# Graph attention layer over destination-sorted edges with normalization and residual

A Trainium2 kernel in Tile, and a series of changes to it. Each change is traced through the code, then its result is given.

Node rows are normalized, multiplied by `wcat` on TensorE and stored in the DRAM `table`, from which GpSimd gathers one row per edge; the first four quads gather `x` instead and are converted on the fly. Edges go in groups of 511, four groups to a quad and a few quads to a super. For each quad `logits` and `add_sources` build attention logits in `U`, for each super `softmax` scans the per-destination maxima, and `sums` adds weighted rows per destination with one-hot matmuls into `acc`, carrying row `WIN` from one group to the next. Generators are interleaved step by step by `together` under `tc.manual_schedule()`, and Tile's slots and semaphores order the engines. `checked` verifies in small steps that the edges are sorted and fit the windows, and sets `flag` for the fallback `tile_any_order`.

## The inputs

The reference program's inputs, by name, type and shape:

~~~text
x: float32 [12500, 128]
src: int32 [200000]
dst: int32 [200000]
edge_attr_64: float32 [200000, 64]
L0_gnn_W_node: float32 [128, 128]
L0_gnn_W_edge: float32 [128, 64]
L0_gnn_a: float32 [4, 96]
~~~

## The kernel

This version passes the check below.

~~~python
from contextlib import ExitStack
import concourse.bass as bass
import concourse.tile as tile
from concourse import mybir
from concourse.masks import make_identity
from concourse._compat import with_exitstack
F32 = mybir.dt.float32
BF16 = mybir.dt.bfloat16
I32 = mybir.dt.int32
AF = mybir.ActivationFunctionType
OP = mybir.AluOpType
AX = mybir.AxisListType
P = 128
H, HD = 4, 32
HW = HD + 1
D = H * HD
EPS = 1e-5
SLOPE = 0.2
LN2 = 0.6931471805599453
R_CNT, R_SRC, ROW = H * HW, H * HW + 1, H * HW + 5
J = 4
GE = J * P
NE = GE - 1
WIN = 96
QG = 4
SBG = 16
PIECES = 3
SIDE = PIECES * H
NODE_T = 9
RAW = 4
SETS = max(NODE_T, QG * J)
PAD = 1 << 20
def blocks(total, step):
    return [(i, min(step, total - i)) for i in range(0, total, step)]
@with_exitstack
def kernel_body(
    ctx: ExitStack,
    tc: tile.TileContext,
    x: bass.AP,
    src: bass.AP,
    src_by_edge: bass.AP,
    dst: bass.AP,
    dst_by_edge: bass.AP,
    dst_rows: bass.AP,
    dst_ends: bass.AP,
    edge_t: bass.AP,
    w_node: bass.AP,
    w_node_t: bass.AP,
    w_edge2: bass.AP,
    a_cols: bass.AP,
    out: bass.AP,
    N: int,
    E: int,
):
    nc = tc.nc
    NP = x.shape[0]
    G = dst_rows.shape[0]
    NT = NP // P
    assert NT * P == NP >= N + WIN and x.shape[1] == D == P
    consts = ctx.enter_context(tc.tile_pool(name="consts", bufs=1))
    dram = ctx.enter_context(tc.tile_pool(name="dram", bufs=1, space=bass.MemoryType.DRAM))
    table = dram.tile([NP, ROW], F32, name="table")
    side = dram.tile([NP, SIDE], BF16, name="side")
    ident = consts.tile([P, P], F32, name="ident")
    make_identity(nc, ident)
    eps = consts.tile([P, 1], F32, name="eps")
    nc.vector.memset(eps, EPS)
    part = consts.tile([P, 1], F32, name="part")
    nc.gpsimd.iota(part, pattern=[[0, 1]], base=0, channel_multiplier=1,
                   allow_small_or_imprecise_dtypes=True)
    lane = consts.tile([P, WIN], F32, name="lane")
    nc.gpsimd.iota(lane, pattern=[[1, WIN]], base=0, channel_multiplier=0,
                   allow_small_or_imprecise_dtypes=True)
    ones = consts.tile([P, P], F32, name="ones")
    nc.vector.memset(ones, 1.0)
    srci = consts.tile([P, G, J], I32, name="srci")
    slot = consts.tile([P, G, J], F32, name="slot")
    node_at = consts.tile([P, G], F32, name="node_at")
    is_last = consts.tile([P, G, J], BF16, name="is_last")
    base = consts.tile([1, G], I32, name="base")
    cont = consts.tile([1, G], F32, name="cont")
    thru = consts.tile([1, G], F32, name="thru")
    flag = consts.tile([1, 1], I32, name="flag")
    quads = blocks(G, QG)
    nq = len(quads)
    raw = RAW
    assert raw == 4 <= nq
    g_raw = sum(quads[raw - 1])
    gath = ctx.enter_context(tc.tile_pool(name="gath", bufs=8))
    GA = {}
    def gather(q, rows, width):
        g0, m = quads[q]
        ga = GA[q] = gath.tile([P, QG, J, ROW], F32, name="ga")
        for i in range(m):
            n = -(-min(E - (g0 + i) * NE + 1, GE) // P)
            if n < J:
                nc.vector.memset(ga[:, i, n:, :], 0.0)
            for j in range(n):
                nc.gpsimd.indirect_dma_start(
                    out=ga[:, i, j, 0:width], out_offset=None, in_=rows,
                    in_offset=bass.IndirectOffsetOnAxis(ap=srci[:, g0 + i, j:j + 1], axis=0))
    def together(*steps):
        steps = list(steps)
        while steps:
            steps = [st for st in steps if next(st, steps) is not steps]
    by_tile = lambda d, t0, T: d.rearrange("(p t) c -> p t c", p=P)[:, t0:t0 + T, :]
    with tc.manual_schedule():
        nc.sync.dma_start(srci[:, :g_raw], src_by_edge[:, :g_raw])
        for q in range(raw):
            gather(q, x, D)
        wcat = consts.tile([P, ROW], F32, name="wcat")
        heads_of = lambda t: t[:, 0:H * HW].rearrange("p (h w) -> p h w", w=HW)
        wblk = consts.tile([P, 2 * H], F32, name="wblk")
        with tc.tile_pool(name="prep", bufs=1) as prep, tc.tile_pool(
            name="prep_ps", bufs=1, space=bass.MemoryType.PSUM
        ) as prep_ps:
            wn = prep.tile([P, D], F32, name="wn")
            nc.scalar.dma_start(wn, w_node)
            we = prep.tile([P, P], F32, name="we")
            nc.scalar.dma_start(we, w_edge2)
            ab = prep.tile([P, 3, H], F32, name="ab")
            nc.scalar.dma_start(ab, a_cols)
            nc.vector.memset(wcat, 0.0)
            nc.scalar.dma_start(heads_of(wcat)[:, :, 0:HD],
                                w_node_t.rearrange("p (h d) -> p h d", d=HD))
            ws_ps = prep_ps.tile([P, 2, H], F32, name="ws_ps")
            nc.tensor.matmul(ws_ps, wn, ab[:, 0:2, :], start=True, stop=True)
            we_ps = prep_ps.tile([P, H], F32, name="we_ps")
            nc.tensor.matmul(we_ps, we, ab[:, 2, :], start=True, stop=True)
            nc.vector.tensor_copy(wcat[:, R_SRC:R_SRC + H], ws_ps[:, 0, :])
            nc.vector.tensor_copy(heads_of(wcat)[:, :, HD], ws_ps[:, 1, :])
            nc.vector.memset(wblk, 0.0)
            half = P // 2
            nc.vector.tensor_copy(wblk[0:half, 0:H], we_ps[0:half, :])
            nc.vector.tensor_copy(wblk[half:P, H:2 * H], we_ps[half:P, :])
        def statistics(pool, rows, T):
            assert nc.vector.BN_STATS_DIM == 6
            stats = pool.tile([P, SETS, 6], F32, name="stats")
            for t in range(T):
                nc.vector.bn_stats(stats[:, t, :], rows[:, t, :])
                if t % 3 == 2 or t == T - 1:
                    yield
            two = stats[:, :T, :].rearrange("p t (o k) -> p t o k", k=3)
            both = pool.tile([P, SETS, 2], F32, name="both")
            nc.vector.tensor_tensor(both[:, :T, :], two[:, :, 0, 1:3], two[:, :, 1, 1:3], op=OP.add)
            apart = pool.tile([P, SETS], F32, name="apart")
            nc.vector.tensor_tensor(apart[:, :T], two[:, :, 0, 1], two[:, :, 1, 1], op=OP.subtract)
            nc.vector.scalar_tensor_tensor(apart[:, :T], apart[:, :T], D / 4, apart[:, :T],
                                           op0=OP.mult, op1=OP.mult)
            nc.vector.tensor_tensor(apart[:, :T], apart[:, :T], both[:, :T, 1], op=OP.add)
            rstd = pool.tile([P, SETS], F32, name="rstd")
            nc.scalar.activation(rstd[:, :T], apart[:, :T], AF.Sqrt, bias=eps, scale=1 / D)
            nc.vector.reciprocal(rstd[:, :T], rstd[:, :T])
            shift = pool.tile([P, SETS], F32, name="shift")
            nc.vector.scalar_tensor_tensor(shift[:, :T], both[:, :T, 0], -0.5, rstd[:, :T],
                                           op0=OP.mult, op1=OP.mult)
            return rstd, shift
        def scaled(to, rows, T, rstd, shift):
            for t in range(T):
                nc.scalar.activation(to[:, t, :], rows[:, t, :], AF.Relu,
                                     bias=shift[:, t:t + 1], scale=rstd[:, t:t + 1])
                if t % 3 == 2 or t == T - 1:
                    yield
        RAWS = {}
        def gathered_inputs(q):
            return GA[q][:, :quads[q][1]].rearrange("p g j r -> p (g j) r")[:, :, 0:D]
        def raw_statistics(pool, q):
            RAWS[q] = yield from statistics(pool, gathered_inputs(q), quads[q][1] * J)
        def raw_scaled(q):
            rows = gathered_inputs(q)
            yield from scaled(rows, rows, quads[q][1] * J, *RAWS.pop(q))
        def several(n, *steps):
            k = 0
            for st in steps:
                for _ in st:
                    k += 1
                    if k % n == 0:
                        yield
        def converted(q, psum, turn_pool, copy):
            ga = GA[q]
            m = quads[q][1]
            made = []
            def turned_over(i):
                hT_ps = psum.tile([P, 512], F32, name="acc")
                hT_ps = hT_ps.rearrange("p (j e) -> p j e", j=J)
                for j in range(J):
                    nc.tensor.transpose(hT_ps[:, j, :], ga[:, i, j, 0:D], ident)
                hT = turn_pool.tile([P, J, P], F32, name="hT_e", bufs=2)
                copy(hT, hT_ps)
                made.append(hT)
            turned_over(0)
            for i in range(m):
                yield
                if i + 1 < m:
                    turned_over(i + 1)
                for k in range(J // 2):
                    row_ps = psum.tile([P, 512], F32, name="acc")
                    row_ps = row_ps.rearrange("p (j e) -> p j e", j=2)
                    for j in range(2):
                        nc.tensor.matmul(row_ps[:, j, :ROW], made[i][:, 2 * k + j, :],
                                         wcat, start=True, stop=True)
                    nc.scalar.copy(ga[:, i, 2 * k:2 * k + 2, :], row_ps[:, :, :ROW])
            rows = ga[:, :m].rearrange("p g j r -> p (g j) r")
            nc.scalar.copy(
                rows[:, :, 0:H * HW].rearrange("p t (h w) -> p t h w", w=HW)[:, :, :, HD],
                ones[:, 0:1].unsqueeze(2).to_broadcast([P, m * J, H]))
            nc.scalar.copy(rows[:, :, R_CNT], ones[:, 0:m * J])
            yield
        stay = ctx.enter_context(tc.tile_pool(name="stay", bufs=1))
        raw_pool = ctx.enter_context(tc.tile_pool(name="raw", bufs=2))
        load = ctx.enter_context(tc.tile_pool(name="load", bufs=3))
        EA, DB, PW = {}, {}, {}
        first = stay.tile([1, G], F32, name="first")
        last = stay.tile([1, G], F32, name="last")
        def fetch_edges(q):
            g0, m = quads[q]
            ea = EA[q] = load.tile([P, QG, 2, P], F32, name="ea")
            nc.sync.dma_start(ea[:, :m], edge_t[:, g0:g0 + m])
            db = DB[q] = load.tile([WIN, QG, GE], I32, name="db", bufs=2)
            nc.sync.dma_start(db[:, :m, :], dst.rearrange("(g e) -> g e", e=GE)[g0:g0 + m]
                              .unsqueeze(0).to_broadcast([WIN, m, GE]))
        with tc.tile_pool(name="node", bufs=2) as node, tc.tile_pool(
            name="node_ps", bufs=2, space=bass.MemoryType.PSUM
        ) as node_ps, tc.tile_pool(name="index", bufs=1) as index, tc.tile_pool(
            name="index_ps", bufs=1, space=bass.MemoryType.PSUM
        ) as index_ps:
            di = index.tile([P, G, J], I32, name="di")
            ends_i = index.tile([1, 2, G], I32, name="ends_i")
            nc.scalar.dma_start(ends_i, dst_ends)
            nc.scalar.dma_start(di, dst_by_edge)
            nc.scalar.dma_start(srci[:, g_raw:], src_by_edge[:, g_raw:])
            def indexed():
                own = index.tile([1, G], F32, name="own")
                nc.vector.tensor_copy(own, ends_i[:, 0, :])
                nc.vector.tensor_copy(last, ends_i[:, 1, :])
                nc.vector.tensor_copy(first, own)
                nc.vector.memset(first[:, 0:1], 0.0)
                yield
                nc.vector.tensor_copy(base, first)
                nc.vector.memset(cont[:, 0:1], 0.0)
                nc.vector.tensor_tensor(cont[:, 1:G], own[:, 1:G], last[:, 0:G - 1],
                                        op=OP.is_equal)
                yield
                nc.vector.tensor_tensor(thru, own, last, op=OP.is_equal)
                nc.vector.tensor_tensor(thru, thru, cont, op=OP.mult)
                wide_ps = []
                for k, of in enumerate((first, last)):
                    w = index_ps.tile([P, G], F32, name=f"wide{k}")
                    nc.tensor.matmul(w, ones[0:1, :], of, start=True, stop=True)
                    wide_ps.append(w)
                yield
                nc.vector.tensor_scalar(node_at, wide_ps[0], part, None, op0=OP.add)
                yield
                nc.vector.tensor_tensor(slot, di, wide_ps[0].unsqueeze(2).to_broadcast([P, G, J]),
                                        op=OP.subtract)
                yield
                nc.vector.tensor_tensor(is_last, di,
                                        wide_ps[1].unsqueeze(2).to_broadcast([P, G, J]),
                                        op=OP.is_equal)
                yield
                nc.vector.tensor_scalar(slot[0:1, :, 0], cont, -1.0, None, op0=OP.add)
                nc.vector.tensor_copy(is_last[0:1, :, 0], thru)
                yield
            ends = [3, 6]
            sizes = ends + [n for _, n in blocks(NT - 2 * sum(ends), NODE_T)] + ends[::-1]
            sets = [(sum(sizes[:k]), T) for k, T in enumerate(sizes)]
            assert NT > 2 * sum(ends)
            XT, HN, MV = {}, {}, {}
            tgt = node.tile([P, NT, H], F32, name="tgt", bufs=1)
            def load_nodes(b):
                if b < len(sets):
                    t0, T = sets[b]
                    XT[b] = node.tile([P, NODE_T, D], F32, name="xt", bufs=5)
                    nc.sync.dma_start(XT[b][:, :T, :], by_tile(x, t0, T))
            def node_statistics(b):
                if b < len(sets):
                    MV[b] = yield from statistics(node, XT[b], sets[b][1])
            def node_scaled(b):
                if b < len(sets):
                    HN[b] = node.tile([P, NODE_T, D], F32, name="hn", bufs=2)
                    yield from scaled(HN[b], XT.pop(b), sets[b][1], *MV.pop(b))
            waiting = []
            def turn_nodes(b, t1, m, row):
                hT_ps = node_ps.tile([P, 512], F32, name="hT_ps")
                hT_ps = hT_ps[:, 0:3 * P].rearrange("p (t e) -> p t e", e=P)
                for t in range(m):
                    nc.tensor.transpose(hT_ps[:, t, :], HN[b][:, t1 + t, :], ident)
                hT = node.tile([P, 3, P], F32, name="hT")
                nc.vector.tensor_copy(hT[:, :m, :], hT_ps[:, :m, :])
                waiting.append((b, t1, m, hT, row))
            def node_values():
                b, t1, m, hT, row = waiting.pop(0)
                row_ps = node_ps.tile([P, 512], F32, name="row_ps")
                row_ps = row_ps[:, 0:3 * 160].rearrange("p (t r) -> p t r", r=160)
                for t in range(m):
                    nc.tensor.matmul(row_ps[:, t, :ROW], hT[:, t, :], wcat, start=True, stop=True)
                nc.scalar.copy(row[:, t1:t1 + m, :], row_ps[:, :m, :ROW])
                t0, T = sets[b]
                if t1 + m < T:
                    return
                one = row[:, :T, 0:H * HW].rearrange("p t (h w) -> p t h w", w=HW)[:, :, :, HD]
                nc.vector.tensor_copy(tgt[:, t0:t0 + T, :], one)
                nc.vector.memset(one, 1.0)
                nc.vector.memset(row[:, :T, R_CNT:R_CNT + 1], 1.0)
                nc.sync.dma_start(by_tile(table, t0, T), row[:, :T, :])
            def pieces():
                tp = node.tile([P, NT, PIECES, H], BF16, name="tp", bufs=1)
                for k in range(PIECES):
                    nc.vector.tensor_copy(tp[:, :, k, :], tgt)
                    if k < PIECES - 1:
                        nc.vector.tensor_tensor(tgt, tgt, tp[:, :, k, :], op=OP.subtract)
                nc.sync.dma_start(side.rearrange("(p t) c -> p (t c)", p=P),
                                  tp.rearrange("p t k h -> p (t k h)"))
            for b in range(4):
                load_nodes(b)
            together(node_statistics(0))
            together(node_statistics(1), node_scaled(0))
            index_steps = indexed()
            norm_raw = several(1, raw_statistics(raw_pool, 0), raw_scaled(0))
            for b, (t0, T) in enumerate(sets):
                load_nodes(b + 4)
                if b >= len(sets) - 3 and b - len(sets) + 3 < min(2, nq):
                    fetch_edges(b - len(sets) + 3)
                row = node.tile([P, NODE_T, ROW], F32, name="row")
                later = node_statistics(b + 2)
                soon = node_scaled(b + 1)
                for t1, m in blocks(T, 3):
                    turn_nodes(b, t1, m, row)
                    if len(waiting) > 1:
                        node_values()
                    next(later, None)
                    next(soon, None)
                    if 4 <= b < 8:
                        next(index_steps, None)
                    if b >= len(sets) - 5:
                        next(norm_raw, None)
                together(later, soon)
            node_values()
            pieces()
            together(index_steps)
            together(norm_raw)
    per = SBG // QG
    ends = [2, 2], [3, 3, 2, 2, 2, 2]
    amid = max(nq - sum(ends[0]) - sum(ends[1]), 0)
    supers = []
    for m in ends[0] + [n for _, n in blocks(amid, per)] + ends[1]:
        q0 = sum(supers[-1]) if supers else 0
        supers += [(q0, min(m, nq - q0))] if q0 < nq else []
    of_quad = {q: s for s, (q0, m) in enumerate(supers) for q in range(q0, q0 + m)}
    assert sorted(of_quad) == list(range(nq))
    with tc.tile_pool(name="work", bufs=2) as work, \
            tc.tile_pool(name="turned", bufs=1) as turned, \
            tc.tile_pool(name="ps", bufs=1, space=bass.MemoryType.PSUM) as ps:
        XW, LG, AT, U, DR = {}, {}, {}, {}, {}
        const_ps = ps.tile([P, WIN + G + QG * H], F32, name="const_ps")
        lane_ps, node_ps = const_ps[:, 0:WIN], const_ps[:, WIN:WIN + G]
        share_ps = const_ps[0:WIN, WIN + G:].rearrange("p (g h) -> p g h", h=H)
        nc.vector.tensor_copy(lane_ps, lane)
        nc.vector.tensor_copy(node_ps, node_at)
        tops = consts.tile([1, H, len(supers) + 1], F32, name="tops")
        nc.vector.memset(tops, 0.0)
        def groups(s):
            q0, m = supers[s]
            g0 = quads[q0][0]
            return g0, quads[q0 + m - 1][0] + quads[q0 + m - 1][1] - g0
        def window(g):
            return nc.values_load(
                base[0:1, g:g + 1], engines=[mybir.EngineType.SP], min_val=0, max_val=N - 1,
                skip_runtime_bounds_check_because="a destination, which is a node")
        def fetch_windows(q):
            g0, m = quads[q]
            pw = PW[q] = load.tile([WIN, QG, SIDE], BF16, name="pw")
            xw = XW[q] = work.tile([WIN, QG, D], F32, name="xw", bufs=8)
            at = [window(g0 + i) for i in range(m)]
            for i in range(m):
                nc.sync.dma_start(pw[:, i, :], side[bass.ds(at[i], WIN), :])
            for i in range(m):
                nc.sync.dma_start(xw[:, i, :], x[bass.ds(at[i], WIN), :])
        def fetch(q):
            if q not in EA:
                fetch_edges(q)
            fetch_windows(q)
            if q not in GA:
                gather(q, table, ROW)
        def fetch_rows(s):
            g0, m = groups(s)
            dr = DR[s] = turned.tile([SBG * H, NE + 2], I32, name="dr", bufs=2)
            nc.sync.dma_start(dr[0:H * m, :],
                              dst_rows[g0:g0 + m, :].unsqueeze(0).to_broadcast([H, m, NE + 2]))
        def open_logits(q):
            if q == supers[of_quad[q]][0]:
                fetch_rows(of_quad[q])
            if q + 2 < nq:
                fetch(q + 2)
            AT[q] = work.tile([WIN, QG, GE], BF16, name="at")
            LG[q] = ps.tile([P, QG, J, PIECES, H], F32, name="lg")
        def logits(q, i):
            g0, m = quads[q]
            if i >= m:
                return
            ea, db, at, lg = EA[q], DB[q], AT[q], LG[q]
            sw = PW[q][:, i, :]
            nc.vector.tensor_tensor(
                at[:, i, :], node_ps[0:WIN, g0 + i:g0 + i + 1].to_broadcast([WIN, GE]), db[:, i, :],
                op=OP.is_equal)
            for w in range(2):
                for j in (2 * w, 2 * w + 1):
                    nc.tensor.matmul(lg[:, i, j].rearrange("p k h -> p (k h)"),
                                     at[:, i, j * P:(j + 1) * P], sw,
                                     start=i + j == 0, stop=False, skip_group_check=True)
                nc.tensor.matmul(lg[:, i, 2 * w:2 * w + 2, 0, :], ea[:, i, w, :], wblk,
                                 start=False, stop=True, skip_group_check=True)
        def add_sources(q):
            s = of_quad[q]
            g0, m = quads[q]
            s0, sm = groups(s)
            if s not in U:
                U[s] = turned.tile([P, J, SBG * H], F32, name="U", bufs=2)
            u = U[s][:, :, 0:sm * H].rearrange("p j (h g) -> p g j h", h=H)[:, g0 - s0:g0 - s0 + m]
            st = work.tile([P, QG, J, H], F32, name="st")
            nc.vector.tensor_reduce(st[:, :m], LG[q][:, :m].rearrange("p g j k h -> p g j h k"),
                                    AX.X, OP.add)
            nc.vector.tensor_tensor(u, st[:, :m], GA[q][:, :m, :, R_SRC:R_SRC + H], op=OP.add)
            for kept in (EA, DB, PW, AT, LG):
                del kept[q]
        class acc_pool:
            @staticmethod
            def tile(shape, dtype, name):
                return ps.tile(shape, dtype, name=name, bufs=3)
        XS = {}
        def softmax(s):
            g0, m = groups(s)
            u = U.pop(s)
            R = m * H
            dr = DR.pop(s)
            kp = turned.tile([SBG * H, GE + 1], F32, name="kp")
            nc.vector.tensor_tensor(kp[:R, 1:GE], dr[:R, 1:NE + 1], dr[:R, 0:NE], op=OP.is_equal)
            nc.vector.memset(kp[:R, GE:GE + 1], 0.0)
            same, same_next = kp[:R, 1:GE], kp[:R, 2:GE + 1]
            t_ps = ps.tile([SBG * H, GE], F32, name="t_ps")
            for j in range(J):
                nc.tensor.transpose(t_ps[:R, j * P:(j + 1) * P], u[:, j, :R], ident)
            low = turned.tile([SBG * H, NE], F32, name="low")
            nc.scalar.mul(low[:R], t_ps[:R, 1:GE], SLOPE)
            yield
            att = t_ps[:R, 1:GE]
            nc.vector.tensor_tensor(att, att, low[:R], op=OP.max)
            run = turned.tile([SBG * H, GE], F32, name="run")
            nc.vector.memset(run[:R, 0:1], 0.0)
            run_e = run[:R, 1:GE]
            nc.vector.tensor_tensor_scan(run_e, same, att, initial=0.0, op0=OP.mult, op1=OP.max)
            ex_ps = ps.tile([P, 2 * J * SBG * H], F32, name="ex_ps", bufs=2)
            other = ex_ps[:, J * SBG * H:]
            row_ps = other[0:1, 0:R]
            nc.tensor.matmul(row_ps, run[:R, GE - 1:GE], ident[:R, :R], start=True, stop=True)
            yield
            ends = turned.tile([1, H, SBG + 1], F32, name="ends")
            nc.vector.tensor_copy(ends[:, :, 0], tops[:, :, s])
            for h in range(H):
                nc.vector.tensor_tensor_scan(ends[:, h, 1:m + 1], thru[:, g0:g0 + m],
                                             row_ps[:, h * m:(h + 1) * m], initial=tops[:, h, s:s + 1],
                                             op0=OP.mult, op1=OP.max)
            nc.vector.tensor_copy(tops[:, :, s + 1], ends[:, :, m])
            into = turned.tile([1, SBG * H], F32, name="into")
            nc.vector.tensor_tensor(into[:, :R].rearrange("o (h g) -> o h g", h=H), ends[:, :, 0:m],
                                    cont[:, g0:g0 + m].unsqueeze(1).to_broadcast([1, H, m]), op=OP.mult)
            col_ps = other[0:R, 0:1]
            nc.tensor.matmul(col_ps, into[:, :R], ones[0:1, 0:1], start=True, stop=True)
            yield
            col = turned.tile([SBG * H, 1], F32, name="col")
            nc.vector.tensor_copy(col[:R], col_ps)
            nc.vector.tensor_tensor_scan(run_e, same, att, initial=col[:R], op0=OP.mult, op1=OP.max)
            top = turned.tile([SBG * H, NE], F32, name="top")
            half = NE // 2
            nc.vector.tensor_tensor_scan(top[:R, half:][:, ::-1], same_next[:, half:][:, ::-1],
                                         run_e[:, half:][:, ::-1], initial=0.0,
                                         op0=OP.mult, op1=OP.max)
            nc.vector.tensor_tensor_scan(top[:R, 0:half][:, ::-1], same_next[:, 0:half][:, ::-1],
                                         run_e[:, 0:half][:, ::-1], initial=top[:R, half:half + 1],
                                         op0=OP.mult, op1=OP.max)
            ex = turned.tile([SBG * H, GE], F32, name="ex")
            nc.vector.memset(ex[:R, 0:1], 0.0)
            nc.vector.tensor_tensor(ex[:R, 1:GE], att, top[:R], op=OP.subtract)
            nc.scalar.activation(ex[:R, 1:GE], ex[:R, 1:GE], AF.Exp)
            fac = turned.tile([SBG * H, 1], F32, name="fac")
            nc.scalar.activation(fac[:R], top[:R, 0:1], AF.Exp, bias=col[:R], scale=-1.0)
            nc.vector.scalar_tensor_tensor(run_e, same_next, 0.0, top[:R],
                                           op0=OP.is_equal, op1=OP.mult)
            diag = turned.tile([SBG * H, SBG * H], F32, name="diag")
            nc.vector.tensor_scalar(diag[:R, :R], ident[:R, :R], fac[:R], None, op0=OP.mult)
            yield
            for j in range(J):
                nc.tensor.transpose(ex_ps[:, j * SBG * H:j * SBG * H + R], ex[:R, j * P:(j + 1) * P],
                                    ident[:R, :R])
            other = acc_pool.tile([P, 512], F32, name="acc")
            fac_ps = other[:, 0:R]
            nc.tensor.matmul(fac_ps, ones[:R, :], diag[:R, :R], start=True, stop=True)
            facs = turned.tile([P, SBG * H], F32, name="facs", bufs=2)
            nc.scalar.copy(facs[:, :R], fac_ps)
            top_ps = other[:, 512 - J * SBG * H:].rearrange("p (j r) -> p j r", j=J)[:, :, 0:R]
            for j in range(J):
                nc.tensor.transpose(top_ps[:, j, :], run[:R, j * P:(j + 1) * P], ident[:R, :R])
            xs = turned.tile([P, J, SBG * H], F32, name="xs", bufs=2)
            nc.scalar.copy(xs[:, :, 0:R], top_ps)
            XS[s] = ex_ps[:, 0:J * SBG * H].rearrange("p (j r) -> p j r", j=J), xs, facs
            yield
        begun = []
        state = {}
        def complete():
            division = state.pop("division", None)
            if begun:
                complete_group(*begun.pop())
            if division:
                divide(*division)
        def complete_group(q, i, ga, hot, pt, acc, fc):
            g0, m = quads[q]
            g = g0 + i
            if g:
                before = state["before"]
                nc.vector.tensor_tensor(
                    ga[0:1, i, 0, 0:H * HW].rearrange("p (h w) -> p h w", w=HW),
                    before[WIN:WIN + 1, 0:H * HW].rearrange("p (h w) -> p h w", w=HW),
                    fc.unsqueeze(2).to_broadcast([1, H, HW]), op=OP.mult)
                nc.scalar.copy(ga[0:1, i, 0, R_CNT:R_CNT + 1], before[WIN:WIN + 1, R_CNT:R_CNT + 1])
            nc.tensor.matmul(acc, hot[:, i, 0, :], ga[:, i, 0, :], start=False, stop=True)
            nc.scalar.copy(pt[:, i, :], acc)
            state["before"] = pt[:, i, :]
            if i == m - 1 or q == nq - 1:
                lo = i if q == nq - 1 else 0
                den = work.tile([WIN, QG, H], F32, name="den")
                nc.scalar.activation(den[:, lo:i + 1, :], pt[0:WIN, lo:i + 1, R_SRC:R_SRC + H],
                                     AF.Exp, scale=-1.0)
                state["division"] = q, pt, den, lo, i + 1
        def sums(q):
            g0, m = quads[q]
            s = of_quad[q]
            s0, sm = groups(s)
            ga = GA.pop(q)
            heads = lambda t: t[:, :, 0:sm * H].rearrange("p j (h g) -> p j h g", h=H)
            ex, xs, facs = XS[s]
            fc = facs[WIN:WIN + 1, 0:sm * H].rearrange("p (h g) -> p h g", h=H)
            pt = work.tile([WIN + 1, QG, ROW], F32, name="pt", bufs=3)
            hot = work.tile([P, QG, J, WIN + 1], F32, name="hot")
            nc.scalar.copy(hot[:, :m, :, WIN], is_last[:, g0:g0 + m, :])
            for i in range(m):
                nc.scalar.copy(ga[:, i, :, R_SRC:R_SRC + H], heads(xs)[:, :, :, g0 - s0 + i])
            for i in range(m):
                g = g0 + i
                val = ga[:, i, :, 0:H * HW].rearrange("p j (h w) -> p j h w", w=HW)
                nc.vector.tensor_tensor(
                    val, val, heads(ex)[:, :, :, g - s0].unsqueeze(3).to_broadcast([P, J, H, HW]),
                    op=OP.mult)
                nc.vector.tensor_tensor(
                    hot[:, i, :, 0:WIN], lane_ps.unsqueeze(1).to_broadcast([P, J, WIN]),
                    slot[:, g, :].unsqueeze(2).to_broadcast([P, J, WIN]), op=OP.is_equal)
                acc = ps.tile([P, 512], F32, name="acc", bufs=3)[0:WIN + 1, 0:ROW]
                for j in range(1, J):
                    nc.tensor.matmul(acc, hot[:, i, j, :], ga[:, i, j, :], start=j == 1, stop=False)
                complete()
                begun.append((q, i, ga, hot, pt, acc, fc[:, :, g - s0]))
                yield
        def divide(q, pt, den, lo, hi):
            n = hi - lo
            xw = XW[q][:, lo:hi]
            pt = pt[0:WIN, lo:hi]
            den = den[:, lo:hi]
            others = work.tile([WIN, QG], F32, name="others")
            nc.vector.tensor_scalar(others[:, :n], pt[:, :, R_CNT], -1.0, float(E),
                                    op0=OP.mult, op1=OP.add)
            nc.vector.tensor_tensor(den, den, others[:, :n].unsqueeze(2).to_broadcast([WIN, n, H]),
                                    op=OP.mult)
            val = pt[:, :, 0:H * HW].rearrange("p g (h w) -> p g h w", w=HW)
            nc.vector.tensor_tensor(den, den, val[:, :, :, HD], op=OP.add)
            nc.vector.reciprocal(share_ps[:, :n, :], den)
            res = work.tile([WIN, QG, D], F32, name="res")
            nc.vector.tensor_tensor(
                res[:, :n, :].rearrange("p g (h d) -> p g h d", d=HD), val[:, :, :, 0:HD],
                share_ps[:, :n, :].unsqueeze(3).to_broadcast([WIN, n, H, HD]), op=OP.mult)
            nc.vector.tensor_tensor(res[:, :n, :], res[:, :n, :], xw, op=OP.add)
            for i in range(n):
                nc.sync.dma_start(out[bass.ds(window(quads[q][0] + lo + i), WIN), :], res[:, i, :])
        def all_logits(q):
            flush()
            open_logits(q)
            for i in range(QG):
                logits(q, i)
                yield
            state["logits"] = q
        def flush():
            if "logits" in state:
                add_sources(state.pop("logits"))
        def late(q, copy=nc.scalar.copy):
            return [converted(q, acc_pool, work, copy)]
        def normed(q):
            return several(2, raw_statistics(raw_pool, q), raw_scaled(q))
        def checked():
            bad = turned.tile([1, 2, G], F32, name="bad")
            nc.vector.tensor_tensor(bad[:, 0, :], last, first, op=OP.subtract)
            yield
            nc.vector.tensor_scalar(bad[:, 0, :], bad[:, 0, :], float(WIN - 1), None, op0=OP.is_gt)
            yield
            nc.vector.tensor_tensor(bad[:, 1, 1:G], first[:, 1:G], first[:, 0:G - 1],
                                    op=OP.subtract)
            yield
            nc.vector.tensor_scalar(bad[:, 1, 1:G], bad[:, 1, 1:G], float(WIN), None, op0=OP.is_gt)
            nc.vector.tensor_scalar(bad[:, 1, 0:1], first[:, G - 1:G], float(N - WIN), None,
                                    op0=OP.is_lt)
            yield
            fell = turned.tile([P, -(-G // P)], F32, name="fell")
            nc.vector.memset(fell, 0.0)
            for k, (g0, n) in enumerate(blocks(G, P)):
                rows = turned.tile([P, NE + 1], I32, name="rows")
                nc.scalar.dma_start(rows[:n], dst_rows[g0:g0 + n, 0:NE + 1])
                falls = turned.tile([P, NE], F32, name="falls")
                yield
                nc.vector.tensor_tensor(falls[:n], rows[:n, 1:NE + 1], rows[:n, 0:NE], op=OP.is_lt)
                yield
                nc.vector.tensor_reduce(fell[:n, k:k + 1], falls[:n], AX.X, OP.max)
                yield
            fell_ps = acc_pool.tile([P, 512], F32, name="acc")[0:1, 0:fell.shape[1]]
            nc.tensor.matmul(fell_ps, ones[:, 0:1], fell, start=True, stop=True)
            worst = turned.tile([1, 3], F32, name="worst")
            nc.vector.tensor_reduce(worst[:, 1:2], fell_ps, AX.X, OP.max)
            yield
            nc.vector.tensor_reduce(worst[:, 0:1], bad.rearrange("o b g -> o (b g)"), AX.X, OP.max)
            yield
            nc.vector.tensor_tensor(worst[:, 2:3], worst[:, 0:1], worst[:, 1:2], op=OP.add)
            nc.vector.tensor_scalar(worst[:, 2:3], worst[:, 2:3], 0.5, None, op0=OP.is_gt)
            nc.vector.tensor_copy(flag, worst[:, 2:3])
            yield
        def softmax_next(s):
            flush()
            yield from softmax(s)
        with tc.manual_schedule():
            for q in range(min(2, nq)):
                fetch(q)
            on_vector = nc.vector.tensor_copy
            together(*late(0, on_vector), normed(1))
            together(*late(1, on_vector), all_logits(0), normed(2))
            for q in range(1, supers[0][1]):
                together(all_logits(q), raw_statistics(raw_pool, 3))
            check_steps = checked()
            for s, (q0, m) in enumerate(supers):
                ahead = list(range(q0 + m, sum(supers[s + 1]))) if s + 1 < len(supers) else []
                now, ahead = ahead[:1], ahead[1:]
                together(*([sums(q0 - 1)] if s else late(2) + [raw_scaled(3)]),
                         *map(all_logits, now), softmax_next(s))
                for k in range(m - 1):
                    now, ahead = ahead[:1], ahead[1:]
                    together(sums(q0 + k), *map(all_logits, now))
                    if s > 4:
                        next(check_steps, None)
                for a in ahead:
                    together(all_logits(a))
                if not s:
                    complete()
                    together(*late(3))
            flush()
            together(sums(nq - 1))
            complete()
            complete()
            together(check_steps)
            redo = nc.values_load(flag[0:1, 0:1], min_val=0, max_val=1)
    with tc.If(redo > 0):
        tile_any_order(tc, x, src, dst, edge_t, table, side, wblk, ident, part, out, by_tile, E)
@with_exitstack
def tile_any_order(ctx, tc, x, src, dst, edge_t, table, side, wblk, ident, part, out, by_tile, E):
    nc = tc.nc
    NP, EP = x.shape[0], src.shape[0]
    NT = NP // P
    pool = ctx.enter_context(tc.tile_pool(name="any", bufs=1))
    psum = ctx.enter_context(tc.tile_pool(name="any_ps", bufs=1, space=bass.MemoryType.PSUM))
    dram = ctx.enter_context(tc.tile_pool(name="any_dram", bufs=1, space=bass.MemoryType.DRAM))
    states = dram.tile([NP + P, ROW], F32, name="states")
    zero = pool.tile([P, 9, ROW], F32, name="zero")
    nc.vector.memset(zero, 0.0)
    for t0, T in blocks(NT, 9):
        nc.sync.dma_start(by_tile(states[0:NP], t0, T), zero[:, :T, :])
    nc.sync.dma_start(states[NP:NP + P, :], zero[:, 0, :])
    trash = pool.tile([P, 1], F32, name="trash")
    nc.vector.tensor_scalar(trash, part, float(NP), None, op0=OP.add)
    mid = pool.tile([P, 1], F32, name="mid")
    nc.vector.memset(mid, 63.0 * LN2)
    power = pool.tile([P, 1], F32, name="power")
    nc.scalar.activation(power, part, AF.Exp, bias=mid, scale=-LN2)
    bound = pool.tile([P, 1], F32, name="bound")
    nc.vector.tensor_scalar(bound, power, 2.5, None, op0=OP.mult)
    pairs = edge_t.rearrange("k g w p -> k (g w) p")
    src_c = src.rearrange("(c p o) -> c p o", p=P, o=1)
    dst_c = dst.rearrange("(c p o) -> c p o", p=P, o=1)
    with tc.For_i(0, EP // (2 * P), 1) as pair:
        eT = pool.tile([P, 1, P], F32, name="any_eT")
        nc.sync.dma_start(eT, pairs[:, bass.ds(pair, 1), :])
        lg = psum.tile([P, 2, H], F32, name="any_lg")
        nc.tensor.matmul(lg, eT[:, 0, :], wblk, start=True, stop=True)
        for c in range(2):
            si = pool.tile([P, 1], I32, name="any_si")
            di = pool.tile([P, 1], I32, name="any_di")
            nc.sync.dma_start(si, src_c[bass.ds(pair * 2 + c, 1)].rearrange("c p o -> (c p) o"))
            nc.sync.dma_start(di, dst_c[bass.ds(pair * 2 + c, 1)].rearrange("c p o -> (c p) o"))
            dfl = pool.tile([P, 1], F32, name="any_df")
            nc.vector.tensor_scalar(dfl, di, float(NP - 1), None, op0=OP.min)
            nc.vector.tensor_copy(di, dfl)
            ga = pool.tile([P, ROW], F32, name="any_ga")
            tg = pool.tile([P, SIDE], BF16, name="any_tg")
            st = pool.tile([P, ROW], F32, name="any_st")
            for o, i, ix in ((ga, table, si), (tg, side, di),
                             (st, states[0:NP], di)):
                nc.gpsimd.indirect_dma_start(
                    out=o, out_offset=None, in_=i,
                    in_offset=bass.IndirectOffsetOnAxis(ap=ix[:, 0:1], axis=0))
            dT = psum.tile([P, P], F32, name="any_dT")
            nc.tensor.transpose(dT, dfl.to_broadcast([P, P]), ident)
            same = pool.tile([P, P], F32, name="any_same")
            nc.vector.tensor_tensor(same, dT, dfl.to_broadcast([P, P]), op=OP.is_equal)
            att = pool.tile([P, H], F32, name="any_att")
            nc.vector.tensor_tensor(att, lg[:, c, :], ga[:, R_SRC:R_SRC + H], op=OP.add)
            for k in range(PIECES):
                nc.vector.tensor_tensor(att, att, tg[:, k * H:(k + 1) * H],
                                        op=OP.add)
            nc.vector.scalar_tensor_tensor(att, att, SLOPE, att, op0=OP.mult, op1=OP.max)
            aT = psum.tile([P, H, P], F32, name="any_aT")
            for h in range(H):
                nc.tensor.transpose(aT[:, h, :], att[:, h:h + 1].to_broadcast([P, P]), ident)
            masked = pool.tile([P, H, P], F32, name="any_masked")
            nc.vector.tensor_tensor(masked, aT, same.unsqueeze(1).to_broadcast([P, H, P]), op=OP.mult)
            top = pool.tile([P, H], F32, name="any_top")
            nc.vector.tensor_reduce(top, masked, AX.X, OP.max)
            old = st[:, R_SRC:R_SRC + H]
            nc.vector.tensor_tensor(top, top, old, op=OP.max)
            ex = pool.tile([P, 2, H], F32, name="any_ex")
            nc.vector.tensor_tensor(ex[:, 0, :], att, top, op=OP.subtract)
            nc.vector.tensor_tensor(ex[:, 1, :], old, top, op=OP.subtract)
            nc.scalar.activation(ex, ex, AF.Exp)
            val = ga[:, 0:H * HW].rearrange("p (h w) -> p h w", w=HW)
            nc.vector.tensor_tensor(val, val, ex[:, 0, :].unsqueeze(2).to_broadcast([P, H, HW]),
                                    op=OP.mult)
            nc.vector.tensor_copy(ga[:, R_SRC:R_SRC + 1], power)
            sums = psum.tile([P, ROW], F32, name="any_sums")
            nc.tensor.matmul(sums[:, 0:R_SRC + 1], same, ga[:, 0:R_SRC + 1], start=True, stop=True)
            acc = st[:, 0:H * HW].rearrange("p (h w) -> p h w", w=HW)
            nc.vector.tensor_tensor(acc, acc, ex[:, 1, :].unsqueeze(2).to_broadcast([P, H, HW]),
                                    op=OP.mult)
            nc.vector.tensor_tensor(st[:, 0:R_SRC], st[:, 0:R_SRC], sums[:, 0:R_SRC], op=OP.add)
            nc.vector.tensor_copy(old, top)
            late = pool.tile([P, 2], F32, name="any_late")
            nc.vector.tensor_tensor(late[:, 0:1], dfl, trash, op=OP.subtract)
            nc.vector.scalar_tensor_tensor(late[:, 1:2], sums[:, R_SRC:R_SRC + 1], bound,
                                           late[:, 0:1], op0=OP.is_lt, op1=OP.mult)
            ati = pool.tile([P, 1], I32, name="any_ati")
            nc.vector.tensor_tensor(ati, late[:, 1:2], trash, op=OP.add)
            nc.gpsimd.indirect_dma_start(
                out=states, out_offset=bass.IndirectOffsetOnAxis(ap=ati[:, 0:1], axis=0),
                in_=st, in_offset=None)
    for t0, T in blocks(NT, 9):
        tab = pool.tile([P, 9, ROW], F32, name="any_tab")
        nc.sync.dma_start(tab[:, :T, :], by_tile(states[0:NP], t0, T))
        xt = pool.tile([P, 9, D], F32, name="any_xt")
        nc.sync.dma_start(xt[:, :T, :], by_tile(x, t0, T))
        others = pool.tile([P, 9], F32, name="any_others")
        nc.vector.tensor_scalar(others[:, :T], tab[:, :T, R_CNT], -1.0, float(E),
                                op0=OP.mult, op1=OP.add)
        den = pool.tile([P, 9, H], F32, name="any_den")
        nc.scalar.activation(den[:, :T, :], tab[:, :T, R_SRC:R_SRC + H], AF.Exp, scale=-1.0)
        nc.vector.tensor_tensor(den[:, :T, :], den[:, :T, :],
                                others[:, :T].unsqueeze(2).to_broadcast([P, T, H]), op=OP.mult)
        val = tab[:, :T, 0:H * HW].rearrange("p t (h w) -> p t h w", w=HW)
        nc.vector.tensor_tensor(den[:, :T, :], den[:, :T, :], val[:, :, :, HD], op=OP.add)
        nc.vector.reciprocal(den[:, :T, :], den[:, :T, :])
        res = pool.tile([P, 9, D], F32, name="any_res")
        nc.vector.tensor_tensor(
            res[:, :T, :].rearrange("p t (h d) -> p t h d", d=HD), val[:, :, :, 0:HD],
            den[:, :T, :].unsqueeze(3).to_broadcast([P, T, H, HD]), op=OP.mult)
        nc.vector.tensor_tensor(res[:, :T, :], res[:, :T, :], xt[:, :T, :], op=OP.add)
        nc.sync.dma_start(by_tile(out, t0, T), res[:, :T, :])
_INS = ['x', 'src', 'dst', 'edge_attr_64', 'L0_gnn_W_node', 'L0_gnn_W_edge', 'L0_gnn_a']
def laid_out(x, src, dst, edge, w_node, w_edge, a):
    import numpy as np
    N, E = x.shape[0], src.shape[0]
    G = -(-E // NE)
    NP = -(-(N + WIN) // P) * P
    fill = G * NE - E
    def grouped(v, pad):
        v = np.concatenate([v, np.full((fill, *v.shape[1:]), pad, v.dtype)])
        v = v.reshape(G, NE, *v.shape[1:])
        return np.concatenate([np.full((G, 1, *v.shape[2:]), pad, v.dtype), v], 1)
    by_edge = lambda v: np.ascontiguousarray(v.reshape(G, J, P).transpose(2, 0, 1))
    minus = np.full(1, -1, dst.dtype)
    places = grouped(dst, PAD)
    before = np.concatenate([minus, places[:-1, -1]])
    after = np.concatenate([places[1:, 1], minus])
    ends = np.stack([places[:, 1], np.concatenate([places[:-1, -1], dst[-1:]])])
    sources = grouped(src, 0)
    et = grouped(edge, 0).reshape(G, 2, 2, P, edge.shape[1]).transpose(2, 4, 0, 1, 3)
    et = et.reshape(P, G, 2, P)
    cols = np.zeros((D, 3, H), a.dtype)
    for h in range(H):
        cols[h * HD:(h + 1) * HD, :, h] = a[h].reshape(3, HD).T
    return {
        "x": np.concatenate([x, np.zeros((NP - N, D), x.dtype)]),
        "src": sources.reshape(-1),
        "src_by_edge": by_edge(sources),
        "dst": places.reshape(-1),
        "dst_by_edge": by_edge(places),
        "dst_rows": np.concatenate([before[:, None], places[:, 1:], after[:, None]], 1),
        "dst_ends": ends[None],
        "edge_t": et,
        "w_node": w_node,
        "w_node_t": w_node.T,
        "w_edge2": np.concatenate([w_edge, w_edge], 1),
        "a_cols": cols,
    }
def kernel(**inputs):
    import numpy as _np
    import concourse.bacc as _bacc
    import concourse.tile as _tile
    from concourse import mybir as _mybir
    from concourse.bass_utils import run_bass_kernel_spmd as _run
    nc = _bacc.Bacc("TRN2", target_bir_lowering=False, num_devices=1)
    arrays, args = {}, []
    for name, v in laid_out(*[_np.asarray(inputs[n]) for n in _INS]).items():
        v = _np.ascontiguousarray(v)
        arrays[f"in_{name}_dram"] = v
        args.append(nc.dram_tensor(f"in_{name}_dram", v.shape, _mybir.dt.from_np(v.dtype), kind="ExternalInput").ap())
    N, E = inputs["x"].shape[0], inputs["src"].shape[0]
    args.append(nc.dram_tensor("out_0_dram", arrays["in_x_dram"].shape, _mybir.dt.float32, kind="ExternalOutput").ap())
    with _tile.TileContext(nc) as tc:
        kernel_body(tc, *args, N, E)
    r = _run(nc, [arrays], core_ids=[0])
    return r.results[0]["out_0_dram"][:N]
~~~

## The check

Each version is built for the chip and then run in the instruction-level simulator with its race detector on. The run must end, and the outputs must be finite and agree with the reference within bounds. A version can fail by a data race (a PSUM bank conflict among them), a semaphore race, a deadlock, NaN or inf, wrong values, a read of memory that it has not written, or a refusal by the build. The simulator fills memory that was never written with NaN and refuses most reads of bytes that still belong to an earlier tile. Tile gives a tile its slot at its first write; tiles of one tag take their slots in the order in which the code first writes them, while other ready work may be reordered; a deadlock over slots is found when the kernel is built.

## Change 1, to the kernel above

~~~diff
--- before.py
+++ after.py
@@ -611,7 +611,7 @@
             for k, (g0, n) in enumerate(blocks(G, P)):
                 rows = turned.tile([P, NE + 1], I32, name="rows")
                 nc.scalar.dma_start(rows[:n], dst_rows[g0:g0 + n, 0:NE + 1])
-                falls = turned.tile([P, NE], F32, name="falls")
+                falls = turned.tile([P, NE], F32, name="low")
                 yield
                 nc.vector.tensor_tensor(falls[:n], rows[:n, 1:NE + 1], rows[:n, 0:NE], op=OP.is_lt)
                 yield
~~~

The change creates `falls` in `checked` under the name `low`, so that it shares the single `turned` slot of that tag with the `low` tile of `softmax`. Two things are to be checked: whether no `low` of `softmax` is first written between the `is_lt` write of `falls` and its `tensor_reduce`, and whether the shared slot covers the partitions and columns of both tiles.

`checked` advances by one `yield` per `next(check_steps, None)`, and a super with `s > 4` makes `m - 1` such calls: three in the four-quad supers of `blocks(amid, per)`, which 5 and 6 are from 38 quads on. Call 5 creates `falls`. Call 6, the last of super 6, writes it with `is_lt`. Call 7 is the `tensor_reduce`, which comes only after super 7's `together(...)` has run `softmax` to its end.

So `falls` holds the one `low` slot when `nc.scalar.mul(low[:R], ...)` of super 7 needs it. That write waits for `tensor_reduce`, the last reader of `falls`. Under `tc.manual_schedule()` Vector keeps the written order, so `tensor_reduce` stands behind `nc.vector.tensor_tensor(att, att, low[:R], op=OP.max)`, and that instruction waits for the `mul`. The circle is closed over one slot.

The size is no obstacle: both tiles have 511 four-byte columns, 2044 bytes, reserved on all 128 partitions. The order alone stops the kernel.

Verdict: it deadlocks.

Result: the version deadlocked.

~~~text
DeadlockException: Deadlock detected!
Tile low_6792 (needed by I-6793, InstActivation from kernel.py::444) is waiting for a slot of tag 'low' (without tag= or offset=, a tile's tag is its name) of pool 'turned' (bufs=1); all of that tag's slots are held by low_6493.
Tile ga_6963 (needed by I-6966, InstDMACopy from kernel.py::99) is waiting for a slot of tag 'ga' (without tag= or offset=, a tile's tag is its name) of pool 'gath' (bufs=8); all of that tag's slots are held by ga_5387, ga_5570, ga_5752, ga_5936, ga_6173, ga_6356, ga_6542, ga_6726.
Tile db_6702 (needed by I-6703, InstDMACopy from kernel.py::220) is waiting for a slot of tag 'db' (without tag= or offset=, a tile's tag is its name) of pool 'load' (bufs=2); all of that tag's slots are held by db_6332, db_6518.
[cut]
~~~

## Change 2, to the kernel above

This one passes the check and is taken as given; some later changes start from it.

~~~diff
--- before.py
+++ after.py
@@ -531,6 +531,18 @@
                 nc.scalar.activation(den[:, lo:i + 1, :], pt[0:WIN, lo:i + 1, R_SRC:R_SRC + H],
                                      AF.Exp, scale=-1.0)
                 state["division"] = q, pt, den, lo, i + 1
+        FREE = 2
+        HOT = {}
+        def marks(q):
+            g0, m = quads[q]
+            hot = work.tile([P, QG, J, WIN + 1], F32, name="hot", bufs=3)
+            nc.scalar.copy(hot[:, :m, :, WIN], is_last[:, g0:g0 + m, :])
+            if q >= nq - FREE:
+                for i in range(m):
+                    for j in range(J):
+                        nc.gpsimd.tensor_scalar(hot[:, i, j, 0:WIN], lane, slot[:, g0 + i, j:j + 1],
+                                                None, op0=OP.is_equal)
+            return hot
         def sums(q):
             g0, m = quads[q]
             s = of_quad[q]
~~~

## Change 3, on top of change 2

~~~diff
--- before.py
+++ after.py
@@ -524,7 +524,7 @@
                 nc.scalar.copy(ga[0:1, i, 0, R_CNT:R_CNT + 1], before[WIN:WIN + 1, R_CNT:R_CNT + 1])
             nc.tensor.matmul(acc, hot[:, i, 0, :], ga[:, i, 0, :], start=False, stop=True)
             nc.scalar.copy(pt[:, i, :], acc)
-            state["before"] = pt[:, i, :]
+            state["before"] = acc if q >= nq - FREE else pt[:, i, :]
             if i == m - 1 or q == nq - 1:
                 lo = i if q == nq - 1 else 0
                 den = work.tile([WIN, QG, H], F32, name="den")
@@ -539,9 +539,9 @@
             nc.scalar.copy(hot[:, :m, :, WIN], is_last[:, g0:g0 + m, :])
             if q >= nq - FREE:
                 for i in range(m):
-                    for j in range(J):
-                        nc.gpsimd.tensor_scalar(hot[:, i, j, 0:WIN], lane, slot[:, g0 + i, j:j + 1],
-                                                None, op0=OP.is_equal)
+                    nc.gpsimd.tensor_tensor(
+                        hot[:, i, :, 0:WIN], lane.unsqueeze(1).to_broadcast([P, J, WIN]),
+                        slot[:, g0 + i, :].unsqueeze(2).to_broadcast([P, J, WIN]), op=OP.is_equal)
             return hot
         def sums(q):
             g0, m = quads[q]
@@ -552,19 +552,22 @@
             ex, xs, facs = XS[s]
             fc = facs[WIN:WIN + 1, 0:sm * H].rearrange("p (h g) -> p h g", h=H)
             pt = work.tile([WIN + 1, QG, ROW], F32, name="pt", bufs=3)
-            hot = work.tile([P, QG, J, WIN + 1], F32, name="hot")
-            nc.scalar.copy(hot[:, :m, :, WIN], is_last[:, g0:g0 + m, :])
+            hot = HOT.pop(q) if q in HOT else marks(q)
             for i in range(m):
                 nc.scalar.copy(ga[:, i, :, R_SRC:R_SRC + H], heads(xs)[:, :, :, g0 - s0 + i])
             for i in range(m):
                 g = g0 + i
+                if q == nq - 1 - FREE and i == 1:
+                    for k in range(FREE):
+                        HOT[nq - FREE + k] = marks(nq - FREE + k)
                 val = ga[:, i, :, 0:H * HW].rearrange("p j (h w) -> p j h w", w=HW)
                 nc.vector.tensor_tensor(
                     val, val, heads(ex)[:, :, :, g - s0].unsqueeze(3).to_broadcast([P, J, H, HW]),
                     op=OP.mult)
-                nc.vector.tensor_tensor(
-                    hot[:, i, :, 0:WIN], lane_ps.unsqueeze(1).to_broadcast([P, J, WIN]),
-                    slot[:, g, :].unsqueeze(2).to_broadcast([P, J, WIN]), op=OP.is_equal)
+                if q < nq - FREE:
+                    nc.vector.tensor_tensor(
+                        hot[:, i, :, 0:WIN], lane_ps.unsqueeze(1).to_broadcast([P, J, WIN]),
+                        slot[:, g, :].unsqueeze(2).to_broadcast([P, J, WIN]), op=OP.is_equal)
                 acc = ps.tile([P, 512], F32, name="acc", bufs=3)[0:WIN + 1, 0:ROW]
                 for j in range(1, J):
                     nc.tensor.matmul(acc, hot[:, i, j, :], ga[:, i, j, :], start=j == 1, stop=False)
@@ -588,7 +591,8 @@
             nc.vector.tensor_tensor(
                 res[:, :n, :].rearrange("p g (h d) -> p g h d", d=HD), val[:, :, :, 0:HD],
                 share_ps[:, :n, :].unsqueeze(3).to_broadcast([WIN, n, H, HD]), op=OP.mult)
-            nc.vector.tensor_tensor(res[:, :n, :], res[:, :n, :], xw, op=OP.add)
+            add = nc.gpsimd if nq - 1 > q >= nq - 1 - FREE else nc.vector
+            add.tensor_tensor(res[:, :n, :], res[:, :n, :], xw, op=OP.add)
             for i in range(n):
                 nc.sync.dma_start(out[bass.ds(window(quads[q][0] + lo + i), WIN), :], res[:, i, :])
         def all_logits(q):
~~~

The change builds `hot` for the last two quads early on GpSimd with broadcast `tensor_tensor`, keeps `acc` as `state["before"]` there, and moves two residual additions to GpSimd. Two things are to be checked: whether each `acc` keeps its slot until `complete_group` has read row `WIN`, and whether three `hot` slots suffice when `marks` runs inside `sums(nq - 1 - FREE)`.

`acc` has three slots. Group i's matmuls write its `acc`; then `complete_group` for group i-1 reads row `WIN` of the tile of i-2 through `before`. These are three tiles, and the `acc` of i+1 takes the slot of i-2, whose readers are written ahead of it. That place holds.

All `hot` tiles now come from `marks` with `bufs=3`. In `sums(nq - 1 - FREE)` the pass i = 0 completes the previous quad's last group, so at `i == 1` one `hot` is in use and two slots remain for `FREE` = 2 tiles. That holds too.

For those two quads `marks` issues `nc.gpsimd.tensor_tensor` with `op=OP.is_equal`, and `lane`, `slot` and `hot` are all F32. With a floating-point output GpSimd's `tensor_tensor` has only pow, add, subtract and mult, so the build refuses the comparison as it is traced. The third `hot` slot also costs 6208 bytes per partition ahead of `turned`, but pool sizes are known only after every tile is traced.

Verdict: the build refuses it.

Result: the version was refused by the build.

~~~text
AssertionError: tensor_tensor on nc.gpsimd: is_equal with in0 dt.float32, in1 dt.float32 and out dt.float32 has no Pool-engine datapath: with a floating-point out the Pool engine runs only pow, or add, subtract and mult on floating-point inputs (neuron-cc: NCC_IBIR766 "the Pool engine only supports pow/add/subtract/mult for float TensorTensor", or NCC_IXCG966 / NCC_IXCG083 when in0 is a 32- or 64-bit integer); use nc.vector.tensor_tensor
  line 662, in kernel_body: together(*([sums(q0 - 1)] if s else late(2) + [raw_scaled(3)]),
  line 105, in together: steps = [st for st in steps if next(st, steps) is not steps]
  line 562, in sums: HOT[nq - FREE + k] = marks(nq - FREE + k)
  line 542, in marks: nc.gpsimd.tensor_tensor(
~~~

## Change 4, to the kernel above

~~~diff
--- before.py
+++ after.py
@@ -609,12 +609,10 @@
             fell = turned.tile([P, -(-G // P)], F32, name="fell")
             nc.vector.memset(fell, 0.0)
             for k, (g0, n) in enumerate(blocks(G, P)):
-                rows = turned.tile([P, NE + 1], I32, name="rows")
+                rows = turned.tile([P, GE], F32, name="ex").bitcast(I32)
                 nc.scalar.dma_start(rows[:n], dst_rows[g0:g0 + n, 0:NE + 1])
-                falls = turned.tile([P, NE], F32, name="falls")
-                yield
+                falls = turned.tile([P, NE], F32, name="low")
                 nc.vector.tensor_tensor(falls[:n], rows[:n, 1:NE + 1], rows[:n, 0:NE], op=OP.is_lt)
-                yield
                 nc.vector.tensor_reduce(fell[:n, k:k + 1], falls[:n], AX.X, OP.max)
                 yield
             fell_ps = acc_pool.tile([P, 512], F32, name="acc")[0:1, 0:fell.shape[1]]
@@ -628,9 +626,6 @@
             nc.vector.tensor_scalar(worst[:, 2:3], worst[:, 2:3], 0.5, None, op0=OP.is_gt)
             nc.vector.tensor_copy(flag, worst[:, 2:3])
             yield
-        def softmax_next(s):
-            flush()
-            yield from softmax(s)
         with tc.manual_schedule():
             for q in range(min(2, nq)):
                 fetch(q)
@@ -639,15 +634,20 @@
             together(*late(1, on_vector), all_logits(0), normed(2))
             for q in range(1, supers[0][1]):
                 together(all_logits(q), raw_statistics(raw_pool, 3))
+            assert supers[0] == (0, 2) and supers[1] == (2, 2)
             check_steps = checked()
             for s, (q0, m) in enumerate(supers):
                 ahead = list(range(q0 + m, sum(supers[s + 1]))) if s + 1 < len(supers) else []
                 now, ahead = ahead[:1], ahead[1:]
-                together(*([sums(q0 - 1)] if s else late(2) + [raw_scaled(3)]),
-                         *map(all_logits, now), softmax_next(s))
+                beside = [sums(q0 - 1)] if s else late(2) + [raw_scaled(3)]
+                beside += late(raw) if s == 1 else []
+                if s == len(supers) - 1:
+                    for _ in range(2):
+                        next(beside[0])
+                together(*beside, *map(all_logits, now), softmax(s))
                 for k in range(m - 1):
                     now, ahead = ahead[:1], ahead[1:]
-                    together(sums(q0 + k), *map(all_logits, now))
+                    together(sums(q0 + k), *map(all_logits, now), *([] if s else [normed(raw)]))
                     if s > 4:
                         next(check_steps, None)
                 for a in ahead:
~~~

The change puts `rows` and `falls` under tags `ex` and `low`, replaces `softmax_next` by `softmax`, advances the last super's `sums`, and adds `normed(raw)` and `late(raw)`. Two things are to be checked: whether `add_sources` has run for every quad of a super before `softmax` pops `U[s]`, and whether `GA[raw]` holds rows of `x` when `normed(raw)` reads it.

`flush` runs `add_sources` for the quad in `state["logits"]`. Without `softmax_next`, only `all_logits` calls it inside the loop. Where `now` holds a quad, `all_logits` precedes `softmax(s)` in `together`, and its first step flushes. In the last super `ahead` is empty, so `softmax(s)` pops `U[s]` with quad `nq - 1` still pending. The tile exists because quad `nq - 2` was flushed earlier, and that first write took the whole slot. `U` has two slots; an earlier super, also of two quads, left its logits in the missing columns, and the transposes read them. The closing `flush()` fills a new `U` that nothing reads. The last quad gets foreign attention.

`gather(q, x, D)` runs for `range(raw)`, quads 0 to 3. `GA[4]` comes from `fetch(4)` in `open_logits(2)`, which calls `gather(q, table, ROW)`. `normed(raw)` normalizes finished rows and `late(raw)` multiplies them by `wcat` again, a second fault, in quad 4. Neither stops the run; both reach `out` and the comparison.

Verdict: it gives wrong values.

Result: the version gave wrong values.

~~~text
output 0 (12500, 128): relative error 6.697e-02 (under 2e-2 is asked for); farthest at (12315, 66): -3.805434226989746 for -0.8216198682785034
~~~

## Change 5, on top of change 2

~~~diff
--- before.py
+++ after.py
@@ -440,7 +440,7 @@
             t_ps = ps.tile([SBG * H, GE], F32, name="t_ps")
             for j in range(J):
                 nc.tensor.transpose(t_ps[:R, j * P:(j + 1) * P], u[:, j, :R], ident)
-            low = turned.tile([SBG * H, NE], F32, name="low")
+            low = turned.tile([P, NE], F32, name="low")
             nc.scalar.mul(low[:R], t_ps[:R, 1:GE], SLOPE)
             yield
             att = t_ps[:R, 1:GE]
@@ -524,7 +524,7 @@
                 nc.scalar.copy(ga[0:1, i, 0, R_CNT:R_CNT + 1], before[WIN:WIN + 1, R_CNT:R_CNT + 1])
             nc.tensor.matmul(acc, hot[:, i, 0, :], ga[:, i, 0, :], start=False, stop=True)
             nc.scalar.copy(pt[:, i, :], acc)
-            state["before"] = pt[:, i, :]
+            state["before"] = acc if q >= nq - FREE else pt[:, i, :]
             if i == m - 1 or q == nq - 1:
                 lo = i if q == nq - 1 else 0
                 den = work.tile([WIN, QG, H], F32, name="den")
@@ -558,6 +558,9 @@
                 nc.scalar.copy(ga[:, i, :, R_SRC:R_SRC + H], heads(xs)[:, :, :, g0 - s0 + i])
             for i in range(m):
                 g = g0 + i
+                if q == nq - 1 - FREE and i == 1:
+                    for k in range(FREE):
+                        HOT[nq - FREE + k] = marks(nq - FREE + k)
                 val = ga[:, i, :, 0:H * HW].rearrange("p j (h w) -> p j h w", w=HW)
                 nc.vector.tensor_tensor(
                     val, val, heads(ex)[:, :, :, g - s0].unsqueeze(3).to_broadcast([P, J, H, HW]),
@@ -623,7 +626,7 @@
             for k, (g0, n) in enumerate(blocks(G, P)):
                 rows = turned.tile([P, NE + 1], I32, name="rows")
                 nc.scalar.dma_start(rows[:n], dst_rows[g0:g0 + n, 0:NE + 1])
-                falls = turned.tile([P, NE], F32, name="falls")
+                falls = turned.tile([P, NE], F32, name="low")
                 yield
                 nc.vector.tensor_tensor(falls[:n], rows[:n, 1:NE + 1], rows[:n, 0:NE], op=OP.is_lt)
                 yield
~~~

The change names `falls` `low`, widens `low` to `P` partitions, carries `acc` in `state["before"]` for the last quads, and stores `marks` results in `HOT` while `sums` builds its own `hot`. Two things are to be checked: whether `falls` is reduced before `softmax` next writes a `low`, and whether the `hot` tiles of `marks` and `sums` can share their tag's slots.

`falls` is written by `is_lt` in one step of `checked` and reduced in the next. A four-quad super with `s > 4` makes three steps, so where 5 and 6 are such supers step 6 ends super 6 and step 7 follows `softmax` of super 7. That `softmax` needs the one `low` slot for `nc.scalar.mul`; the slot waits for `tensor_reduce`, which stands on Vector behind the `max` that reads the new `low`. This is a circle, but slots are assigned in scheduling, on leaving the `TileContext`.

`work` is opened with `bufs=2`, and `sums` creates `hot` without a count of its own, so the tag starts with two slots. `marks` asks for the same tag of the same pool with `bufs=3`. A tag has one slot count in a pool, which is why the class `acc_pool` passes `bufs=3` to match the `acc` of `sums`.

The first `marks` call comes in `sums(nq - 1 - FREE)` at `i == 1`, long after `sums(0)` fixed the tag at two. The build refuses that `tile()` call while tracing, before any scheduling can meet the circle.

Verdict: the build refuses it.

Result: the version was refused by the build.

~~~text
AssertionError: In a pool, same tags must have the same bufs, align_bytes and offset, but bufs 3 != 2 or align_bytes 32 != 32 or offset None != None for hot
  line 661, in kernel_body: together(*([sums(q0 - 1)] if s else late(2) + [raw_scaled(3)]),
  line 105, in together: steps = [st for st in steps if next(st, steps) is not steps]
  line 563, in sums: HOT[nq - FREE + k] = marks(nq - FREE + k)
  line 538, in marks: hot = work.tile([P, QG, J, WIN + 1], F32, name="hot", bufs=3)
~~~

## Change 6, on top of change 2

~~~diff
--- before.py
+++ after.py
@@ -440,7 +440,7 @@
             t_ps = ps.tile([SBG * H, GE], F32, name="t_ps")
             for j in range(J):
                 nc.tensor.transpose(t_ps[:R, j * P:(j + 1) * P], u[:, j, :R], ident)
-            low = turned.tile([SBG * H, NE], F32, name="low")
+            low = turned.tile([P, NE], F32, name="low")
             nc.scalar.mul(low[:R], t_ps[:R, 1:GE], SLOPE)
             yield
             att = t_ps[:R, 1:GE]
@@ -524,7 +524,7 @@
                 nc.scalar.copy(ga[0:1, i, 0, R_CNT:R_CNT + 1], before[WIN:WIN + 1, R_CNT:R_CNT + 1])
             nc.tensor.matmul(acc, hot[:, i, 0, :], ga[:, i, 0, :], start=False, stop=True)
             nc.scalar.copy(pt[:, i, :], acc)
-            state["before"] = pt[:, i, :]
+            state["before"] = acc if q >= nq - FREE else pt[:, i, :]
             if i == m - 1 or q == nq - 1:
                 lo = i if q == nq - 1 else 0
                 den = work.tile([WIN, QG, H], F32, name="den")
@@ -552,8 +552,7 @@
             ex, xs, facs = XS[s]
             fc = facs[WIN:WIN + 1, 0:sm * H].rearrange("p (h g) -> p h g", h=H)
             pt = work.tile([WIN + 1, QG, ROW], F32, name="pt", bufs=3)
-            hot = work.tile([P, QG, J, WIN + 1], F32, name="hot")
-            nc.scalar.copy(hot[:, :m, :, WIN], is_last[:, g0:g0 + m, :])
+            hot = HOT.pop(q) if q in HOT else marks(q)
             for i in range(m):
                 nc.scalar.copy(ga[:, i, :, R_SRC:R_SRC + H], heads(xs)[:, :, :, g0 - s0 + i])
             for i in range(m):
@@ -562,9 +561,10 @@
                 nc.vector.tensor_tensor(
                     val, val, heads(ex)[:, :, :, g - s0].unsqueeze(3).to_broadcast([P, J, H, HW]),
                     op=OP.mult)
-                nc.vector.tensor_tensor(
-                    hot[:, i, :, 0:WIN], lane_ps.unsqueeze(1).to_broadcast([P, J, WIN]),
-                    slot[:, g, :].unsqueeze(2).to_broadcast([P, J, WIN]), op=OP.is_equal)
+                if q < nq - FREE:
+                    nc.vector.tensor_tensor(
+                        hot[:, i, :, 0:WIN], lane_ps.unsqueeze(1).to_broadcast([P, J, WIN]),
+                        slot[:, g, :].unsqueeze(2).to_broadcast([P, J, WIN]), op=OP.is_equal)
                 acc = ps.tile([P, 512], F32, name="acc", bufs=3)[0:WIN + 1, 0:ROW]
                 for j in range(1, J):
                     nc.tensor.matmul(acc, hot[:, i, j, :], ga[:, i, j, :], start=j == 1, stop=False)
@@ -588,7 +588,8 @@
             nc.vector.tensor_tensor(
                 res[:, :n, :].rearrange("p g (h d) -> p g h d", d=HD), val[:, :, :, 0:HD],
                 share_ps[:, :n, :].unsqueeze(3).to_broadcast([WIN, n, H, HD]), op=OP.mult)
-            nc.vector.tensor_tensor(res[:, :n, :], res[:, :n, :], xw, op=OP.add)
+            add = nc.gpsimd if nq - 1 > q >= nq - 1 - FREE else nc.vector
+            add.tensor_tensor(res[:, :n, :], res[:, :n, :], xw, op=OP.add)
             for i in range(n):
                 nc.sync.dma_start(out[bass.ds(window(quads[q][0] + lo + i), WIN), :], res[:, i, :])
         def all_logits(q):
@@ -623,10 +624,9 @@
             for k, (g0, n) in enumerate(blocks(G, P)):
                 rows = turned.tile([P, NE + 1], I32, name="rows")
                 nc.scalar.dma_start(rows[:n], dst_rows[g0:g0 + n, 0:NE + 1])
-                falls = turned.tile([P, NE], F32, name="falls")
-                yield
+                yield
+                falls = turned.tile([P, NE], F32, name="low")
                 nc.vector.tensor_tensor(falls[:n], rows[:n, 1:NE + 1], rows[:n, 0:NE], op=OP.is_lt)
-                yield
                 nc.vector.tensor_reduce(fell[:n, k:k + 1], falls[:n], AX.X, OP.max)
                 yield
             fell_ps = acc_pool.tile([P, 512], F32, name="acc")[0:1, 0:fell.shape[1]]
~~~

The change makes `sums` obtain `hot` from `marks`, uses `acc` as `state["before"]` and GpSimd additions near the end, and writes and reduces `falls`, now tagged `low`, in one step. Two things are to be checked: whether `acc` keeps its slot until `complete_group` reads it as `before`, and whether `falls` and `softmax`'s `low` never need their one slot at once.

`acc` has three slots. Group i's matmuls write its `acc`; then `complete_group` for i-1 reads row `WIN` of `before`, the tile of i-2, and makes its own `acc` the next `before`. Tile i+1 takes the slot of i-2, whose readers are written earlier and need nothing of i+1. `softmax` also uses `acc`, but its last run ends beside `sums(nq - 3)`, before any quad keeps `acc`; `checked` reads its one `acc` in the step that writes it, when at most two others are live.

`falls` is written and reduced in one step, with no `yield` between the two Vector instructions. Check steps follow a `together(...)` that exhausted `softmax`, so the reader of the old `low` is ahead on Vector. For the slot, the next `nc.scalar.mul` waits for a `tensor_reduce` already in front of that `softmax`. Both tiles are `[P, NE]`.

`HOT` stays empty, so `marks` makes every `hot`, always with `bufs=3`. Scalar writes column `WIN`; GpSimd writes columns 0 to 95 for the last two quads, Vector for the others. All 97 columns that the matmuls read are written.

Verdict: it passes the check.

Result: the version passed the check.
